# Token-routed gated expert layer followed by a top-two routed feed-forward layer

A Trainium2 kernel in Tile, and a series of changes to it. Each change is traced through the code, then its result is given.

The kernel sorts 2048 tokens by expert with counting matmuls and scans, which gives 13 passes of 128 rows and 4 passes made of four 32-row quarters. For each pass GpSimd gathers the rows by indirect DMA, SP loads the expert matrices at register-held offsets, TensorE runs `up` and `down`, and a second indirect DMA scatters the result to `out`. The normalised rows are transposed into `hT2`, and the feed-forward part computes its first layer with seven half-size products instead of eight, then the second layer, then gated sums over all tokens in `acc` and `accT`. Only rows 0 to 7 of `out` receive the feed-forward term, through the final product `o`. Most of the feed-forward work sits in generators that `step()` advances between passes and after them; the framework derives all semaphores from tile accesses, and the `bufs` of each pool, or of a tile call that names its own, limit how many tiles of a tag are live.

## The reference

~~~python
import numpy as np
import jax
import jax.numpy as jnp
def _softmax(x, axis=-1):
    return jax.nn.softmax(x, axis=axis)
def _gelu(x):
    return jax.nn.gelu(x, approximate=True)
def _silu(x):
    return jax.nn.silu(x)
def _sigmoid(x):
    return jax.nn.sigmoid(x)
def _layernorm(x, axis=-1, eps=1e-05):
    m = jnp.mean(x, axis=axis, keepdims=True)
    v = jnp.var(x, axis=axis, keepdims=True)
    return (x - m) / jnp.sqrt(v + eps)
def _scatter_add(tgt, idx, src, axis=0):
    return tgt.at[idx].add(src)
def _segment_sum(src, seg, n):
    return jax.ops.segment_sum(src, seg, n)
kernel_name = 'mk_flamingo_gated_d1_seqx_r4_244abd'
def setup_inputs(seed: int=0):
    np.random.seed(seed)
    _w = jnp.asarray
    def _rec_inputs():
        import jax
        import jax.numpy as jnp
        _rk = jax.random.key(seed)
        x = -0.000125 + 0.9999 * jax.random.normal(jax.random.fold_in(_rk, 1), (4, 512, 512), jnp.float32)
        _lenS = 512 - jax.random.randint(jax.random.fold_in(_rk, 7), (4,), 0, max(1, 512 // 4) + 1, jnp.int32)
        _lenS2 = 512 - jax.random.randint(jax.random.fold_in(_rk, 8), (4,), 0, max(1, 512 // 4) + 1, jnp.int32)
        itok_BxS_13_99985 = jax.random.randint(jax.random.fold_in(_rk, 11), (4, 512), 13, 99986, jnp.int32)
        _ctx_2048P = jax.random.normal(jax.random.fold_in(_rk, 12), (4, 16, 512), jnp.float32)
        _ctx_2048c = jax.random.dirichlet(jax.random.fold_in(_rk, 512), 0.3 * jnp.ones((16,), jnp.float32), (4, 512))
        _ctx_2048t = jnp.einsum('bsk,bkd->bsd', _ctx_2048c, _ctx_2048P)
        _ctx_2048t = _ctx_2048t * jax.lax.rsqrt(jnp.mean(jnp.square(_ctx_2048t)) + 1e-12) * 0.953939
        ctx_2048 = 6.82029e-06 + 0.0200006 * (_ctx_2048t + 0.3 * jax.random.normal(jax.random.fold_in(_rk, 612), (4, 512, 512), jnp.float32))
        _g = jax.random.normal(jax.random.fold_in(_rk, 9001), (2, 1), jnp.float32)
        _g = jnp.sign(_g) * jnp.maximum(jnp.abs(_g), 1.0) + (_g == 0) * 1.0
        g_xattn = _g[0]
        g_ffn = _g[1]
        return (x, itok_BxS_13_99985, ctx_2048, g_xattn, g_ffn)
    x, itok_BxS_13_99985, ctx_2048, g_xattn, g_ffn = _rec_inputs()
    def _L0_xattn_setup():
        import jax, jax.numpy as jnp
        import numpy as np
        B, S, D = (4, 1024, 512)
        E = 4
        F = 2048 // E
        VOCAB = 25000
        key = jax.random.key(seed)
        k1, k2, k3, k4, k5 = jax.random.split(key, 5)
        hidden_states = jax.random.normal(k1, (B, S, D), dtype=jnp.float32)
        token_ids = jax.random.randint(k2, (B, S), 0, VOCAB, dtype=jnp.int64)
        Wg = jax.random.normal(k3, (E, F, D), dtype=jnp.float32) * 0.02
        Wu = jax.random.normal(k4, (E, F, D), dtype=jnp.float32) * 0.02
        Wd = jax.random.normal(k5, (E, D, F), dtype=jnp.float32) * 0.02
        return {'hidden_states': hidden_states, 'token_ids': token_ids, 'Wg': Wg, 'Wu': Wu, 'Wd': Wd}
    _L0_xattn_all = _L0_xattn_setup()
    _L0_xattn_in = {k: v for k, v in _L0_xattn_all.items() if k in ()}
    del _L0_xattn_all
    def _L0_ffn_setup():
        import jax, jax.numpy as jnp
        import numpy as np
        TOP_K = 2
        key = jax.random.key(seed)
        ks = jax.random.split(key, 5)
        B, S, D, INTER, E = (4, 512, 512, 512, 8)
        x = jax.random.normal(ks[0], (B, S, D), dtype=jnp.float32)
        w1 = jax.random.normal(ks[1], (INTER, D), dtype=jnp.float32) * (1.0 / np.sqrt(D))
        w3 = jax.random.normal(ks[2], (INTER, INTER), dtype=jnp.float32) * (1.0 / np.sqrt(INTER))
        w2 = jax.random.normal(ks[3], (D, INTER), dtype=jnp.float32) * (1.0 / np.sqrt(INTER))
        wr = jax.random.normal(ks[4], (E, D), dtype=jnp.float32) * (1.0 / np.sqrt(D))
        return {'x': x, 'w1': w1, 'w3': w3, 'w2': w2, 'wr': wr}
    _L0_ffn_all = _L0_ffn_setup()
    _L0_ffn_in = {k: v for k, v in _L0_ffn_all.items() if k in ('w1', 'w3', 'w2', 'wr')}
    del _L0_ffn_all
    return {'x': x, 'itok_BxS_13_99985': itok_BxS_13_99985, 'ctx_2048': ctx_2048, 'g_xattn': g_xattn, 'g_ffn': g_ffn, 'L0_ffn_w1': _L0_ffn_in['w1'], 'L0_ffn_w3': _L0_ffn_in['w3'], 'L0_ffn_w2': _L0_ffn_in['w2'], 'L0_ffn_wr': _L0_ffn_in['wr']}
def reference(x, itok_BxS_13_99985, ctx_2048, g_xattn, g_ffn, L0_ffn_w1, L0_ffn_w3, L0_ffn_w2, L0_ffn_wr):
    import jax
    import jax.numpy as jnp
    def _L0_xattn_ref(hidden_states, token_ids, Wg, Wu, Wd):
        import jax, jax.numpy as jnp
        import numpy as np
        B, S, D = (4, 1024, 512)
        E = 4
        F = 2048 // E
        VOCAB = 25000
        tokens_per_expert = VOCAB // E
        tid = jnp.clip(token_ids, 0, VOCAB - 1)
        expert_ids = jnp.minimum(tid // tokens_per_expert, E - 1)
        out = jnp.zeros_like(hidden_states)
        for e in range(E):
            g = jax.nn.silu(jnp.einsum('bsd,fd->bsf', hidden_states, Wg[e]))
            u = jnp.einsum('bsd,fd->bsf', hidden_states, Wu[e])
            y = jnp.einsum('bsf,df->bsd', g * u, Wd[e])
            out = jnp.where((expert_ids == e)[..., None], y, out)
        return out
    def _L0_ffn_ref(x, w1, w3, w2, wr):
        import jax, jax.numpy as jnp
        import numpy as np
        TOP_K = 2
        B, S, D = x.shape
        xr = x.reshape(-1, D)
        route_probs = jax.nn.softmax(xr @ wr.T, axis=-1)
        routes_k, indices_k = jax.lax.top_k(route_probs, TOP_K)
        gates = routes_k / jnp.sum(routes_k, axis=-1, keepdims=True)
        h = jax.nn.silu(xr @ w1.T)
        h = jax.nn.silu(h @ w3.T)
        h = h @ w2.T
        out = jnp.zeros_like(xr)
        for k in range(TOP_K):
            out = out.at[indices_k[:, k]].add(gates[:, k:k + 1] * h)
        return out.reshape(B, S, D)
    x = x + jnp.tanh(g_xattn[0]) * _L0_xattn_ref(_layernorm(x, axis=-1), itok_BxS_13_99985, ctx_2048, ctx_2048, ctx_2048)
    x = x + jnp.tanh(g_ffn[0]) * _L0_ffn_ref(_layernorm(x, axis=-1), L0_ffn_w1, L0_ffn_w3, L0_ffn_w2, L0_ffn_wr)
    return x
~~~

## The kernel

This version passes the check below.

~~~python
from contextlib import ExitStack
import concourse.bass as bass
import concourse.tile as tile
from concourse import mybir
from concourse.masks import make_identity
from concourse._compat import with_exitstack
F32 = mybir.dt.float32
BF16 = mybir.dt.bfloat16
F16 = mybir.dt.float16
I32 = mybir.dt.int32
I16 = mybir.dt.int16
AF = mybir.ActivationFunctionType
ALU = mybir.AluOpType
AX = mybir.AxisListType
SP = mybir.EngineType.SP
ACT = mybir.EngineType.Activation
P = 128
EPS = 1e-5
BOUNDS = (6250.0, 12500.0, 18750.0)
@with_exitstack
def tile_gated_moe_ffn(
    ctx: ExitStack,
    tc: tile.TileContext,
    x: bass.AP,
    ids: bass.AP,
    ctxT: bass.AP,
    g_xattn: bass.AP,
    g_ffn: bass.AP,
    w1T: bass.AP,
    w3T: bass.AP,
    w2T: bass.AP,
    wrT: bass.AP,
    out: bass.AP,
):
    nc = tc.nc
    NT, D = x.shape
    E = ctxT.shape[0] // D
    NR = 8
    Q = wrT.shape[1]
    KC = D // P
    NJ = NT // P
    NP = NJ + 1
    NF = NJ - (E - 1)
    G = P // Q
    assert E == 4 and G == 4
    TB = 1024
    NB = NT // TB
    HB = TB // 2
    TT = HB // P
    assert NB == 2 and KC == 4
    const = ctx.enter_context(tc.tile_pool(name="const", bufs=1))
    mp = ctx.enter_context(tc.tile_pool(name="mp", bufs=7))
    xp = ctx.enter_context(tc.tile_pool(name="xp", bufs=5))
    work = ctx.enter_context(tc.tile_pool(name="work", bufs=3))
    small = ctx.enter_context(tc.tile_pool(name="small", bufs=4))
    ps_mm = ctx.enter_context(tc.tile_pool(name="ps_mm", bufs=2, space=bass.MemoryType.PSUM))
    ps_x = ctx.enter_context(tc.tile_pool(name="ps_x", bufs=2, space=bass.MemoryType.PSUM))
    ps_y = ctx.enter_context(tc.tile_pool(name="ps_y", bufs=1, space=bass.MemoryType.PSUM))
    ps_tp = ctx.enter_context(tc.tile_pool(name="ps_tp", bufs=2, space=bass.MemoryType.PSUM))
    ps_acc = ctx.enter_context(tc.tile_pool(name="ps_acc", bufs=1, space=bass.MemoryType.PSUM))
    positions = ExitStack()
    pos = positions.enter_context(tc.tile_pool(name="pos", bufs=1))
    on_the_way = {
        "lane", "atlane12", "atlane4", "passes", "what", "place", "over", "rank_in", "incl",
        "keep", "cum", "hot", "before", "later", "stepped", "behind", "ones", "place0", "number",
        "idt", "pad", "psum", "padded", "lanes", "inpass",
    }
    def ct_(shape, dtype, name):
        if name in on_the_way:
            return pos.tile(list(shape), dtype, tag=name, name=name)
        return const.tile(list(shape), dtype, tag=name, name=name)
    idt = ct_([P, NJ], I32, "idt")
    nc.sync.dma_start(idt, ids)
    gates = ct_([P, 2], F32, "gates")
    def load_w(src, name):
        w = ct_([P, KC, src.shape[1]], F32, name)
        nc.sync.dma_start(w, src.rearrange("(k p) f -> p k f", p=P))
        return w
    cum = ct_([P, E + 1, NJ], BF16, "cum")
    nc.vector.memset(cum[:, 0, :], 1.0)
    nc.vector.memset(cum[:, E, :], 0.0)
    ones = ct_([P, P], BF16, "ones")
    nc.vector.memset(ones, 1.0)
    keep = ct_([P, E, NJ], F32, "keep")
    nc.vector.memset(keep, 1.0)
    nc.vector.memset(keep[:, :, 0:1], 0.0)
    ones_f = ct_([P, 2 * E], F32, "ones_f")
    nc.vector.memset(ones_f, 1.0)
    extra = ct_([P, 2, E], F32, "extra")
    nc.vector.memset(extra[:, 0, :], 0.0)
    nc.vector.memset(extra[:, 1, :], float(Q - 1))
    whole = ct_([P, 2, E], I32, "whole")
    nc.vector.memset(whole[:, 0, :], -P)
    nc.vector.memset(whole[:, 1, :], -Q)
    cut = ct_([P, 2 * E + 1], F32, "cut")
    nc.vector.memset(cut, 0.0)
    bounds = ct_([P, E - 1], F32, "bounds")
    for e in range(1, E):
        nc.vector.memset(bounds[:, e - 1 : e], BOUNDS[e - 1])
    steps = ct_([P, 2 * E - 1], F32, "steps")
    nc.vector.memset(steps, float(D))
    nc.vector.memset(steps[:, E - 1 : E], float(-(E - 1) * D))
    before = ct_([P, P], BF16, "before")
    nc.gpsimd.memset(before, -1.0)
    nc.gpsimd.affine_select(
        out=before, in_=before, pattern=[[-1, P]], compare_op=ALU.is_ge,
        fill=0.0, base=0, channel_multiplier=1,
    )
    H = 12
    lane = ct_([P, P, H], I16, "lane")
    nc.gpsimd.iota(lane, pattern=[[1, P], [0, H]], base=0, channel_multiplier=0)
    passes = ct_([P, NP, NJ], I16, "passes")
    nc.gpsimd.iota(passes, pattern=[[P, NP], [0, NJ]], base=0, channel_multiplier=0)
    number = ct_([P, NJ], F16, "number")
    nc.gpsimd.iota(
        number, pattern=[[1, NJ]], base=1, channel_multiplier=NJ,
        allow_small_or_imprecise_dtypes=True,
    )
    NU = NF + (NP - NF) * G
    place0 = ct_([P, NU], F32, "place0")
    nc.gpsimd.iota(
        place0[:, 0:NF], pattern=[[P, NF]], base=0, channel_multiplier=0,
        allow_small_or_imprecise_dtypes=True,
    )
    nc.gpsimd.iota(
        place0[:, NF:NU], pattern=[[Q, NU - NF]], base=NF * P, channel_multiplier=0,
        allow_small_or_imprecise_dtypes=True,
    )
    ident = ct_([P, P], F32, "ident")
    make_identity(nc, ident)
    rank = ct_([P, TT, NR], F32, "rank")
    for e in range(NR):
        nc.gpsimd.memset(rank[:, :, e : e + 1], float(NR - e))
    tg = ct_([P, 2], F32, "tg")
    nc.scalar.activation(tg, ones_f[:, 0:2], AF.Silu)
    nc.vector.tensor_tensor(
        cum[:, 1:E, :],
        idt.unsqueeze(1).to_broadcast([P, E - 1, NJ]),
        bounds.unsqueeze(2).to_broadcast([P, E - 1, NJ]),
        ALU.is_ge,
    )
    hot = ct_([P, E, NJ], BF16, "hot")
    nc.vector.tensor_sub(hot, cum[:, 0:E, :], cum[:, 1 : E + 1, :])
    cnt = ps_mm.tile([P, 2, E, NJ], F32, tag="mm", name="cnt")
    nc.tensor.matmul(cnt[:, 0], ones, hot, start=True, stop=True)
    nc.tensor.matmul(cnt[:, 1], before, hot, start=True, stop=True)
    idle = ps_mm.tile([P, D], F32, tag="mm", name="idle")
    def busy(n):
        for _ in range(n):
            nc.tensor.matmul(idle, ones, ones.unsqueeze(1).to_broadcast([P, D // P, P]), start=True, stop=True)
    busy(10)
    incl = ct_([P, E, NJ], F32, "incl")
    nc.vector.tensor_tensor_scan(
        incl.rearrange("p e j -> p (e j)"),
        keep.rearrange("p e j -> p (e j)"),
        cnt[:, 0].rearrange("p e j -> p (e j)"),
        0.0, ALU.mult, ALU.add,
    )
    num = ct_([P, 2, E], I32, "num")
    nc.vector.tensor_tensor(
        num, incl[:, :, NJ - 1].unsqueeze(1).to_broadcast([P, 2, E]), extra, ALU.add
    )
    size = ct_([P, 3, E], I32, "size")
    nc.vector.tensor_tensor(size[:, 0:3:2, :], num, whole, ALU.bitwise_and)
    nc.vector.tensor_sub(size[:, 1, :], size[:, 2, :], size[:, 0, :])
    def wide(a):
        return a.unsqueeze(2).to_broadcast([P, E, NJ])
    rank_in = ct_([P, E, NJ], F32, "rank_in")
    nc.vector.tensor_add(rank_in, incl, cnt[:, 1])
    nc.vector.tensor_tensor_scan(
        cut[:, 1 : 2 * E + 1], ones_f, size[:, 0:2, :].rearrange("p h e -> p (h e)"),
        0.0, ALU.mult, ALU.add,
    )
    over = ct_([P, E, NJ], F32, "over")
    nc.vector.tensor_tensor(over, rank_in, wide(size[:, 0, :]), ALU.is_ge)
    jump = ct_([P, E], F32, "jump")
    nc.vector.tensor_sub(jump, cut[:, E : 2 * E], cut[:, 1 : E + 1])
    place = ct_([P, E, NJ], F32, "place")
    nc.vector.tensor_tensor(place, rank_in, wide(cut[:, 0:E]), ALU.add)
    nc.vector.tensor_tensor(over, over, wide(jump), ALU.mult)
    start = ct_([P, 2 * E - 1], F32, "start")
    nc.vector.scalar_tensor_tensor(start, cut[:, 1 : 2 * E], 0.0, steps, ALU.is_le, ALU.mult)
    nc.vector.tensor_add(place, place, over)
    which0 = ct_([P, 1], I32, "which0")
    with nc.allow_low_precision("whole numbers below 4096"):
        nc.vector.tensor_reduce(which0, start, AX.X, ALU.add)
    nc.vector.tensor_mul(place, place, hot)
    padded = ct_([P, NJ], I16, "padded")
    with nc.allow_low_precision("whole numbers below 4096"):
        nc.vector.tensor_reduce(padded, place.rearrange("p e j -> p j e"), AX.X, ALU.add)
    lanes = ct_([P, NJ], I16, "lanes")
    nc.vector.tensor_single_scalar(lanes, padded, P - 1, op=ALU.bitwise_and)
    inpass = ct_([P, NJ], I16, "inpass")
    nc.vector.tensor_single_scalar(inpass, padded, -P, op=ALU.bitwise_and)
    atlane = [ct_([P, P, n], F16, f"atlane{n}") for n in (H, NJ - H)]
    def at_lane(h):
        j, n = (0, H) if h == 0 else (H, NJ - H)
        return nc.vector.tensor_tensor(
            atlane[h],
            lane[:, :, 0:n],
            lanes[:, j : j + n].unsqueeze(1).to_broadcast([P, P, n]),
            ALU.is_equal,
        )
    at_lane(0)
    what = ct_([P, NP, NJ], F16, "what")
    nc.vector.tensor_tensor(
        what, passes, inpass.unsqueeze(1).to_broadcast([P, NP, NJ]), ALU.is_equal
    )
    nc.vector.tensor_tensor(
        what, what, number.unsqueeze(1).to_broadcast([P, NP, NJ]), ALU.mult
    )
    at_lane(1)
    tok = ps_x.tile([P, NP], F32, tag="x", name="tok")
    for j in range(NJ):
        nc.tensor.matmul(
            tok, atlane[j // H][:, :, j % H], what[:, :, j], start=(j == 0), stop=(j == NJ - 1)
        )
    which = ct_([P, NU], I32, "which")
    later = ct_([P, 2 * E, NU], F32, "later")
    stepped = ct_([P, 2 * E - 1, NU], F32, "stepped")
    busy(21)
    from_row = ct_([P, NP], I32, "from_row")
    nc.vector.tensor_scalar(from_row, tok, -1.0, 0.0, ALU.add, ALU.max)
    nc.vector.tensor_tensor(
        later,
        place0.unsqueeze(1).to_broadcast([P, 2 * E, NU]),
        cut[:, 1 : 2 * E + 1].unsqueeze(2).to_broadcast([P, 2 * E, NU]),
        ALU.is_ge,
    )
    nc.vector.tensor_tensor(
        stepped,
        later[:, 0 : 2 * E - 1],
        steps.unsqueeze(2).to_broadcast([P, 2 * E - 1, NU]),
        ALU.mult,
    )
    with nc.allow_low_precision("whole numbers below 4096"):
        nc.vector.tensor_reduce(which, stepped.rearrange("p e n -> p n e"), AX.X, ALU.add)
    first = ct_([P, NU - NF], I32, "first")
    to_row = ct_([P, NP], I32, "to_row")
    def row_tables():
        pad = ct_([P, NP], F32, "pad")
        nc.vector.tensor_scalar(pad, tok, 1.0, float(4 * NT), ALU.is_lt, ALU.mult)
        nc.vector.scalar_tensor_tensor(to_row, tok, -1.0, pad, ALU.add, ALU.add)
        pads = ct_([P, E], F32, "pads")
        nc.vector.tensor_sub(pads, size[:, 2, :], num[:, 0, :])
        behind = ct_([P, E, NU - NF], F32, "behind")
        nc.vector.tensor_tensor(
            behind,
            later[:, E : 2 * E, NF:NU],
            pads.unsqueeze(2).to_broadcast([P, E, NU - NF]),
            ALU.mult,
        )
        psum = ct_([P, NU - NF], F32, "psum")
        nc.vector.tensor_reduce(psum, behind.rearrange("p e n -> p n e"), AX.X, ALU.add)
        nc.vector.tensor_sub(psum, place0[:, NF:NU], psum)
        nc.vector.tensor_scalar(
            first, psum, float(-(NB - 1) * TB), float(TB), ALU.add, ALU.min
        )
    hT2 = [ct_([P, KC, TB + (Q if b == NB - 1 else 0)], F32, f"hT2_{b}") for b in range(NB)]
    s1 = ct_([P, KC, TB], F32, "s1")
    acc = ps_acc.tile([P, D], F32, tag="acc", name="acc")
    accT = ps_acc.tile([P, KC, NR], F32, tag="acc", name="accT")
    aT = ct_([P, KC, Q], F32, "aT")
    nc.gpsimd.memset(aT, 0.0)
    x_first = ct_([P, P], F32, "x_first")
    nc.gpsimd.memset(x_first, 0.0)
    def moments(xt, name):
        st = small.tile([P, 6], F32, tag="st", name=f"st_{name}")
        nc.vector.bn_stats(st, xt)
        mv = small.tile([P, 2], F32, tag="mv", name=f"mv_{name}")
        nc.vector.bn_aggr(mv, st)
        return mv
    def inverse_roots(mvs_, names):
        n = range(len(names))
        def new(tag):
            return [small.tile([P, 1], F32, tag=tag, name=f"{tag}_{name}") for name in names]
        v, r, q, w, rs = new("v"), new("r"), new("q"), new("w"), new("rs")
        for i in n:
            nc.vector.tensor_scalar_add(v[i], mvs_[i][:, 1:2], EPS)
        for i in n:
            nc.vector.tensor_scalar(
                r[i].bitcast(I32), v[i].bitcast(I32), -0.5, float(0x5F3759DF), ALU.mult, ALU.add
            )
        for i in n:
            nc.vector.scalar_tensor_tensor(q[i], r[i], v[i], r[i], ALU.mult, ALU.mult)
        for i in n:
            nc.vector.tensor_scalar(w[i], q[i], 0.375, -1.25, ALU.mult, ALU.add)
        for i in n:
            nc.vector.tensor_scalar(w[i], w[i], q[i], 1.875, ALU.mult, ALU.add)
        for i in n:
            nc.vector.tensor_mul(r[i], r[i], w[i])
        for i in n:
            nc.vector.scalar_tensor_tensor(q[i], r[i], v[i], r[i], ALU.mult, ALU.mult)
        for i in n:
            nc.vector.tensor_scalar(q[i], q[i], -0.5, 1.5, ALU.mult, ALU.add)
        for i in n:
            nc.vector.tensor_mul(rs[i], r[i], q[i])
        return rs
    def transposed(h, name):
        tp = ps_tp.tile([P, KC * P], F32, tag="tp", name=f"tp_{name}")
        for k in range(KC):
            nc.tensor.transpose(tp[:, k * P : (k + 1) * P], h[:, k * P : (k + 1) * P], ident)
        return tp
    order = [0, 1, 2, 3, 4, 5, NF, 6, 7, 8, NF + 1, 9, 10, NF + 2, 11, 12, NF + 3]
    assert sorted(order) == list(range(NP))
    xs, x1s, mvs, rss, hs, hTs, gTs, gs, hs2, mats = {}, {}, {}, {}, {}, {}, {}, {}, {}, {}
    def gather(p):
        xt = xp.tile([P, D], F32, tag="x", name=f"x_{p}")
        nc.gpsimd.indirect_dma_start(
            out=xt,
            out_offset=None,
            in_=x,
            in_offset=bass.IndirectOffsetOnAxis(ap=from_row[:, p : p + 1], axis=0),
        )
        xs[p] = xt
    def centre(p):
        mvs[p] = moments(xs[p], f"a{p}")
        hs[p] = work.tile([P, D], F32, tag="h", bufs=4, name=f"h_a{p}")
        nc.vector.tensor_scalar(hs[p], xs[p], mvs[p][:, 0:1], None, ALU.subtract)
    def scale(*ps):
        for p, rs in zip(ps, inverse_roots([mvs.pop(p) for p in ps], [f"a{p}" for p in ps])):
            rss[p] = rs
    def turn_in(p):
        tp = transposed(hs.pop(p), f"a{p}")
        hTs[p] = work.tile([P, KC * P], F32, tag="hT", bufs=2, name=f"hT_{p}")
        nc.scalar.copy(hTs[p], tp)
    def first_in(p):
        st = small.tile([P, 6], F32, tag="st", name=f"st_a{p}")
        nc.vector.bn_stats(st, xs[p])
        mvs[p] = small.tile([P, 2], F32, tag="mv", name=f"mv_a{p}")
        nc.vector.bn_aggr(mvs[p], st)
        hTs[p] = work.tile([P, KC * P], F32, tag="hT", bufs=2, name=f"hT_{p}")
        n = D // 2
        for i in range(2):
            h = work.tile([P, n], F32, tag="h", bufs=4, name=f"h_a{p}_{i}")
            nc.vector.tensor_scalar(
                h, xs[p][:, i * n : (i + 1) * n], mvs[p][:, 0:1], None, ALU.subtract
            )
            tp = ps_tp.tile([P, n], F32, tag="tp", name=f"tp_a{p}_{i}")
            for k in range(n // P):
                nc.tensor.transpose(tp[:, k * P : (k + 1) * P], h[:, k * P : (k + 1) * P], ident)
            nc.scalar.copy(hTs[p][:, i * n : (i + 1) * n], tp)
    def load(p):
        n0, n = (p, 1) if p < NF else (NF + (p - NF) * G, G)
        mats[p] = []
        for i in range(n0, n0 + n):
            at = nc.values_load(
                look_up(i),
                engines=[SP],
                min_val=0,
                max_val=(E - 1) * D,
                skip_runtime_bounds_check_because="an expert's number, times D",
            )
            m = mp.tile([P, KC, D], F32, tag="m", name=f"m_{i}")
            nc.sync.dma_start(m, ctxT[bass.ds(at, D), :].rearrange("(k p) f -> p k f", p=P))
            mats[p].append(m)
    def expert_product(out_ps, lhs, p, inside=None):
        n = P // len(mats[p])
        for k in range(KC):
            if k == KC - 1 and inside is not None:
                inside()
            for i, m in enumerate(mats[p]):
                nc.tensor.matmul(
                    out_ps[i * n : (i + 1) * n, :],
                    lhs[:, k * P + i * n : k * P + (i + 1) * n],
                    m[:, k, :],
                    start=(k == 0),
                    stop=(k == KC - 1),
                )
    def up(p, inside=None):
        z = ps_mm.tile([P, D], F32, tag="mm", name=f"z_{p}")
        expert_product(z, hTs.pop(p), p, inside)
        g = work.tile([P, D], F32, tag="g", bufs=2, name=f"g_{p}")
        rs = rss.pop(p)
        nc.scalar.activation(g, z, AF.Silu, scale=rs)
        nc.vector.scalar_tensor_tensor(g, z, rs, g, ALU.mult, ALU.mult)
        gs[p] = g
    def turn_mid(p):
        tp = transposed(gs.pop(p), f"g{p}")
        gT = work.tile([P, KC * P], F32, tag="gT", bufs=2, name=f"gT_{p}")
        nc.scalar.copy(gT, tp)
        gTs[p] = gT
    def down(p):
        y = ps_mm.tile([P, D], F32, tag="mm", name=f"y_{p}")
        expert_product(y, gTs.pop(p), p)
        mats.pop(p)
        xt = xs.pop(p)
        nc.vector.scalar_tensor_tensor(xt, y, tg[:, 0:1], xt, ALU.mult, ALU.add)
        nc.gpsimd.indirect_dma_start(
            out=out,
            out_offset=bass.IndirectOffsetOnAxis(ap=to_row[:, p : p + 1], axis=0),
            in_=xt,
            in_offset=None,
            bounds_check=NT - 1,
            oob_is_err=False,
        )
        x1s[p] = xt
    def norms(p_in, p_out):
        if p_out is None:
            return
        xt = x1s.pop(p_out)
        mv = [moments(xt, f"f{p_out}")]
        names = [f"f{p_out}"]
        if p_in is not None:
            mv.append(mvs.pop(p_in))
            names.append(f"a{p_in}")
        rs = inverse_roots(mv, names)
        h = work.tile([P, D], F32, tag="h", bufs=4, name=f"h_f{p_out}")
        nc.vector.tensor_scalar(h, xt, mv[0][:, 0:1], rs[0], ALU.subtract, ALU.mult)
        hs2[p_out] = h
        if p_in is not None:
            rss[p_in] = rs[-1]
    def turn_out(p):
        tp = transposed(hs2.pop(p), f"f{p}").rearrange("p (k t) -> p k t", k=KC)
        if p < NF:
            b, t = divmod(p, TB // P)
            nc.scalar.copy(hT2[b][:, :, t * P : (t + 1) * P], tp)
            return
        for i in range(G):
            n = (p - NF) * G + i
            place = NF * P + n * Q - (NB - 1) * TB
            at = nc.values_load(
                first[0:1, n : n + 1],
                engines=[ACT],
                min_val=min(place - E * (Q - 1), TB),
                max_val=min(place, TB),
                skip_runtime_bounds_check_because="its place less at most E (Q - 1) pads, at most TB",
            )
            nc.scalar.copy(hT2[NB - 1][:, :, bass.ds(at, Q)], tp[:, :, i * Q : (i + 1) * Q])
    def route(b, lt):
        def st(name, shape=(P, TT, NR)):
            return small.tile(list(shape), F32, tag=name, name=f"{name}_{b}")
        def wide(a):
            return a.unsqueeze(2).to_broadcast([P, TT, NR])
        def first_max(src, i):
            mx = st(f"mx{i}", (P, TT))
            nc.vector.tensor_reduce(mx, src, AX.X, ALU.max)
            oh = st(f"oh{i}")
            nc.vector.tensor_tensor(oh, src, wide(mx), ALU.is_equal)
            nc.vector.tensor_mul(oh, oh, rank)
            rk = st(f"rk{i}", (P, TT))
            nc.vector.tensor_reduce(rk, oh, AX.X, ALU.max)
            nc.vector.tensor_tensor(oh, oh, wide(rk), ALU.is_equal)
            return mx, oh
        l1 = lt[:, :, 0:NR]
        m1, oh1 = first_max(l1, 1)
        l2 = st("l2")
        nc.vector.scalar_tensor_tensor(l2, oh1, -1e30, l1, ALU.mult, ALU.add)
        m2, oh2 = first_max(l2, 2)
        d = st("d", (P, TT))
        nc.vector.tensor_sub(d, m1, m2)
        half = st("half", (P, TT))
        nc.scalar.activation(half, d, AF.Tanh, scale=0.5)
        p1 = st("p1", (P, TT))
        nc.vector.tensor_scalar(p1, half, 0.5, 0.5, ALU.mult, ALU.add)
        p2 = st("p2", (P, TT))
        nc.vector.tensor_scalar(p2, half, -0.5, 0.5, ALU.mult, ALU.add)
        g = small.tile([P, TT, Q], F32, tag="g", bufs=2, name=f"g_{b}")
        nc.gpsimd.memset(g, 0.0)
        nc.vector.tensor_tensor(oh1, oh1, wide(p1), ALU.mult)
        nc.vector.tensor_tensor(oh2, oh2, wide(p2), ALU.mult)
        nc.vector.tensor_add(g[:, :, 0:NR], oh1, oh2)
        return g
    def sums_of_w1():
        h = D // 2
        a11, a12 = w1[:, 0:2, 0:h], w1[:, 2:4, 0:h]
        a21, a22 = w1[:, 0:2, h:D], w1[:, 2:4, h:D]
        ss = [ffp.tile([P, 2, h], F32, tag=f"S{i}", name=f"S{i}") for i in range(1, 5)]
        w1_sums.extend((a11, a12, a22, ss))
        nc.vector.tensor_add(ss[0], a21, a22)
        yield
        nc.vector.tensor_sub(ss[1], ss[0], a11)
        yield
        nc.vector.tensor_sub(ss[2], a11, a21)
        yield
        nc.vector.tensor_sub(ss[3], a12, ss[1])
        yield
    def sums_of_hT(b):
        lgs = [logits(b, half) for half in range(2)]
        b11, b12 = hT2[b][:, 0:2, 0:HB], hT2[b][:, 0:2, HB:TB]
        b21, b22 = hT2[b][:, 2:4, 0:HB], hT2[b][:, 2:4, HB:TB]
        ts = [ffp.tile([P, 2, HB], F32, tag=f"T{i}", name=f"T{i}_{b}") for i in range(1, 5)]
        nc.vector.tensor_sub(ts[0], b12, b11)
        lts[b] = [turned(b, half, lg) for half, lg in enumerate(lgs)]
        nc.vector.tensor_sub(ts[1], b22, ts[0])
        nc.vector.tensor_sub(ts[2], b22, b12)
        nc.vector.tensor_sub(ts[3], b21, ts[1])
        return b11, b21, b22, ts
    def first_layer(b):
        a11, a12, a22, (sa1, sa2, sa3, sa4) = w1_sums
        b11, b21, b22, (t1, t2, t3, t4) = hT_sums[b]
        xs_, c1s, u2s, ys, c7s = {}, {}, {}, {}, {}
        late = []
        def product(out_ps, a, bb, c, start):
            for k in range(2):
                nc.tensor.matmul(
                    out_ps,
                    a[:, k, c * P : (c + 1) * P],
                    bb[:, k, :],
                    start=start and k == 0,
                    stop=k == 1,
                    skip_group_check=True,
                )
        def kept(ps, name, c):
            t = ffp.tile([P, HB], F32, tag=name, name=f"{name}_{b}_{c}")
            nc.scalar.copy(t, ps)
            return t
        def active(m, half, ps, other=None):
            to = s1[:, m, half * HB : (half + 1) * HB]
            if other is not None:
                nc.vector.tensor_add(to, ps, other)
                late.append(to)
            else:
                nc.scalar.activation(to, ps, AF.Silu)
        def catch_up():
            for to in late:
                nc.scalar.activation(to, to, AF.Silu)
            late.clear()
        def p1(c):
            xs_[c] = ps_x.tile([P, HB], F32, tag="x", name=f"X_{b}_{c}")
            product(xs_[c], a11, b11, c, True)
            c1s[c] = kept(xs_[c], "c1", c)
        def p2(c):
            z = ps_mm.tile([P, HB], F32, tag="mm", name=f"Z_{b}_{c}")
            product(z, a12, b21, c, True)
            active(c, 0, z, c1s.pop(c))
        def p6(c):
            product(xs_[c], sa2, t2, c, False)
            u2s[c] = kept(xs_[c], "u2", c)
        def p7(c):
            ys[c] = ps_y.tile([P, HB], F32, tag="y", name=f"Y_{b}_{c}")
            product(ys[c], sa3, t3, c, True)
            c7s[c] = kept(ys[c], "c7", c)
        def p5(c):
            product(xs_[c], sa1, t1, c, False)
            active(2 + c, 1, xs_[c], c7s.pop(c))
        def p4(c):
            product(ys[c], a22, t4, c, False)
            active(2 + c, 0, ys.pop(c), u2s.pop(c))
        def p3(c):
            product(xs_[c], sa4, b22, c, False)
            active(c, 1, xs_.pop(c))
        todo = [
            (p1, 0), (p2, 0), (p1, 1), (p2, 1), (p6, 0), (p7, 0), (p5, 0),
            (p4, 0), (p3, 0), (p6, 1), (p7, 1), (p5, 1), (p4, 1), (p3, 1),
        ]
        for i, (f, c) in enumerate(todo):
            f(c)
            if i % 2 == 1:
                yield
                catch_up()
    def logits(b, half):
        lg = ps_x.tile([P, P], F32, tag="x", name=f"lg_{b}_{half}")
        for k in range(KC):
            cols = hT2[b][:, k, half * HB : (half + 1) * HB].rearrange("p (t c) -> p t c", t=TT)
            for i in range(P // Q):
                nc.tensor.matmul(
                    lg[i * Q : (i + 1) * Q, :],
                    wr[:, k, :],
                    cols[:, :, i * Q : (i + 1) * Q],
                    start=(k == 0),
                    stop=(k == KC - 1),
                )
        return lg
    def turned(b, half, lg):
        lt = small.tile([P, TT, Q], F32, tag="lt", bufs=2, name=f"lt_{b}_{half}")
        nc.vector.transpose(lt.rearrange("p t q -> p (t q)"), lg)
        return lt
    def ffn(b):
        yield from first_layer(b)
        for half in range(2):
            yield from second_layer(2 * b + half, route(2 * b + half, lts[b][half]))
    NH = 2 * NB
    def second_layer(b, g):
        c_b = b % 2 * HB
        def gated(t, half=None):
            c0, n = (0, D) if half is None else (half * D // 2, D // 2)
            v = ps_mm.tile([P, n], F32, tag="mm", name=f"v_{b}_{t}_{c0}")
            for k in range(KC):
                nc.tensor.matmul(
                    v,
                    s1[:, k, c_b + t * P : c_b + (t + 1) * P],
                    w3[:, k, c0 : c0 + n],
                    start=(k == 0),
                    stop=(k == KC - 1),
                )
            s2 = work.tile([P, n], F32, tag="s2", bufs=5, name=f"s2_{b}_{t}_{c0}")
            nc.scalar.activation(s2, v, AF.Silu)
            return s2
        def add(t, s2):
            nc.tensor.matmul(
                acc[t * Q : (t + 1) * Q, :],
                g[:, t, :],
                s2,
                start=(b == 0),
                stop=(b == NH - 1 if t < TT - 2 else b == NH - 2),
            )
        def pay():
            for f, t, s2 in owed:
                f(t, s2)
            owed.clear()
        def add_turned(t, k, s2):
            nc.tensor.matmul(
                accT[:, k, :],
                s2,
                g[:, t, 0:NR],
                start=(t == TT - 2 and k == 0),
                stop=(t == TT - 1 and k == KC - 1),
                skip_group_check=True,
            )
        s2s = []
        if b < NH - 1:
            for t in range(TT):
                s2s.append(gated(t))
                if t == 0:
                    pay()
                yield
            owed.extend((add, t, s2s[t]) for t in range(TT))
            return
        for t in range(TT - 1):
            s2s.append(gated(t))
            if t == 0:
                pay()
            yield
        for t in range(TT - 2):
            add(t, s2s[t])
        a = work.tile([P, D], F32, tag="g", bufs=2, name="a")
        nc.scalar.copy(a, acc)
        half0 = gated(TT - 1, 0)
        for k in range(KC):
            add_turned(TT - 2, k, s2s[TT - 2][:, k * P : (k + 1) * P])
        tp = transposed(a, "sum")
        nc.vector.tensor_reduce(
            aT[:, :, 0:NR],
            tp.rearrange("p (k t q) -> p k q t", k=KC, t=TT)[:, :, 0:NR, :],
            AX.X,
            ALU.add,
        )
        def finish(i, s2):
            n = KC // 2
            for k in range(n):
                add_turned(TT - 1, i * n + k, s2[:, k * P : (k + 1) * P])
            ks = slice(i * n, (i + 1) * n)
            nc.vector.tensor_add(aT[:, ks, 0:NR], aT[:, ks, 0:NR], accT[:, ks, :])
        finish(0, half0)
        half1 = gated(TT - 1, 1)
        out_product(0, KC // 2)
        finish(1, half1)
    o = []
    def out_product(i0, i1):
        if not o:
            o.append(ps_mm.tile([P, P], F32, tag="mm", name="o"))
        for i in range(i0, i1):
            for k in range(KC):
                nc.tensor.matmul(
                    o[0][k * Q : (k + 1) * Q, :],
                    aT[:, i, :],
                    w2[:, i, k * P : (k + 1) * P],
                    start=(i == 0),
                    stop=(i == KC - 1),
                )
    SHORT = 1
    last = {b: max(i for i, p in enumerate(order) if min(p // (TB // P), NB - 1) == b) for b in range(NB)}
    running, hT_sums, lts, w1_sums = [], {}, {}, []
    def step():
        if running:
            r = next(running[0], 0)
            if r == 0:
                running.pop(0)
            if r in (0, SHORT):
                step()
    row_tables()
    positions.close()
    ffp = ctx.enter_context(tc.tile_pool(name="ffp", bufs=1))
    held = ct_([P, NU], I32, "held")
    def look_up(i):
        return which0[0:1, :] if i == order[0] else held[0:1, i : i + 1]
    load(order[0])
    gather(order[0])
    one = slice(order[1], order[1] + 1)
    nc.gpsimd.tensor_copy(held[0:1, one], which[0:1, one])
    load(order[1])
    for i in range(1, 5):
        gather(order[i])
    rest = slice(order[1] + 1, NU)
    nc.gpsimd.tensor_copy(held[0:1, rest], which[0:1, rest])
    first_in(order[0])
    scale(order[0])
    centre(order[1])
    scale(order[1])
    load(order[2])
    nc.sync.dma_start(gates[:, 0:1], g_xattn.to_broadcast([P, 1]))
    nc.sync.dma_start(gates[:, 1:2], g_ffn.to_broadcast([P, 1]))
    load(order[3])
    up(order[0], inside=lambda: turn_in(order[1]))
    centre(order[2])
    scale(order[2])
    up(order[1], inside=lambda: turn_mid(order[0]))
    turn_in(order[2])
    centre(order[3])
    nc.scalar.activation(tg, gates, AF.Tanh)
    down(order[0])
    turn_mid(order[1])
    norms(order[3], order[0])
    load(order[4])
    summing = sums_of_w1()
    owed = []
    for i in range(2, NP + 2):
        if i < NP:
            up(order[i])
        if i + 1 < NP:
            turn_in(order[i + 1])
        if i + 2 < NP:
            centre(order[i + 2])
        if i + 3 < NP:
            gather(order[i + 3])
            load(order[i + 3])
        if i <= NP:
            down(order[i - 1])
        turn_out(order[i - 2])
        if i <= NP:
            norms(order[i + 2] if i + 2 < NP else None, order[i - 1])
        step()
        if i > NP:
            step()
        if 5 <= i < 9:
            next(summing)
        if i == 2:
            w1 = load_w(w1T, "w1")
            wr = load_w(wrT, "wr")
        if i == 7:
            w3 = load_w(w3T, "w3")
            w2 = load_w(w2T, "w2")
        if i < NP:
            turn_mid(order[i])
        for b in range(NB):
            if last[b] == i - 2:
                hT_sums[b] = sums_of_hT(b)
                running.append(ffn(b))
        if last[0] != i - 2:
            step()
    fetched = False
    while running:
        step()
        if not fetched and len(running) == 1:
            for k in range(KC):
                nc.sync.dma_start(x_first[k * Q : k * Q + NR, :], out[0:NR, k * P : (k + 1) * P])
            fetched = True
    out_product(KC // 2, KC)
    ob = work.tile([P, P], F32, tag="ob", bufs=1, name="ob")
    nc.vector.scalar_tensor_tensor(ob, o[0], tg[:, 1:2], x_first, ALU.mult, ALU.add)
    for k in range(KC):
        eng = nc.sync if k % 2 == 0 else nc.scalar
        eng.dma_start(out[0:NR, k * P : (k + 1) * P], ob[k * Q : k * Q + NR, :])
def kernel(
    x, itok_BxS_13_99985, ctx_2048, g_xattn, g_ffn, L0_ffn_w1, L0_ffn_w3, L0_ffn_w2, L0_ffn_wr
):
    import numpy as np
    import concourse.bacc as bacc
    from concourse.bass_utils import run_bass_kernel_spmd
    x = np.asarray(x)
    B, S, D = x.shape
    c = np.asarray(ctx_2048)
    given = {
        "x": x.reshape(B * S, D),
        "ids": np.asarray(itok_BxS_13_99985).reshape(P, -1),
        "ctxT": c.transpose(0, 2, 1).reshape(-1, D),
        "g_xattn": np.asarray(g_xattn).reshape(1, 1),
        "g_ffn": np.asarray(g_ffn).reshape(1, 1),
        "w1T": np.asarray(L0_ffn_w1).T,
        "w3T": np.asarray(L0_ffn_w3).T,
        "w2T": np.asarray(L0_ffn_w2).T,
        "wrT": np.pad(np.asarray(L0_ffn_wr).T, ((0, 0), (0, 32 - len(L0_ffn_wr)))),
    }
    nc = bacc.Bacc("TRN2", target_bir_lowering=False, num_devices=1)
    arrays, args = {}, []
    for name, a in given.items():
        a = np.ascontiguousarray(a)
        arrays[f"in_{name}_dram"] = a
        args.append(
            nc.dram_tensor(
                f"in_{name}_dram", a.shape, mybir.dt.from_np(a.dtype), kind="ExternalInput"
            ).ap()
        )
    args.append(nc.dram_tensor("out_0_dram", (B * S, D), F32, kind="ExternalOutput").ap())
    with tile.TileContext(nc) as tc, tc.manual_schedule():
        tile_gated_moe_ffn(tc, *args)
    r = run_bass_kernel_spmd(nc, [arrays], core_ids=[0])
    return np.asarray(r.results[0]["out_0_dram"]).reshape(B, S, D)
~~~

## The check

Each version is built for the chip and then run in the instruction-level simulator with its race detector on. The run must end, and the outputs must be finite and agree with the reference within bounds. A version can fail by a data race (a PSUM bank conflict among them), a semaphore race, a deadlock, NaN or inf, wrong values, a read of memory that it has not written, or a refusal by the build. The simulator fills memory that was never written with NaN and refuses most reads of bytes that still belong to an earlier tile. Tile gives a tile its slot at its first write; tiles of one tag take their slots in the order in which the code first writes them, while other ready work may be reordered; a deadlock over slots is found when the kernel is built.

## Change 1, to the kernel above

This one passes the check and is taken as given; a later change starts from it.

~~~diff
--- before.py
+++ after.py
@@ -496,7 +496,7 @@
                 nc.tensor.matmul(
                     out_ps,
                     a[:, k, c * P : (c + 1) * P],
-                    bb[:, k, :],
+                    bb[:, k],
                     start=start and k == 0,
                     stop=k == 1,
                     skip_group_check=True,
~~~

## Change 2, on top of change 1

~~~diff
--- before.py
+++ after.py
@@ -53,6 +53,7 @@
     xp = ctx.enter_context(tc.tile_pool(name="xp", bufs=5))
     work = ctx.enter_context(tc.tile_pool(name="work", bufs=3))
     small = ctx.enter_context(tc.tile_pool(name="small", bufs=4))
+    dram = ctx.enter_context(tc.tile_pool(name="dram", bufs=1, space=bass.MemoryType.DRAM))
     ps_mm = ctx.enter_context(tc.tile_pool(name="ps_mm", bufs=2, space=bass.MemoryType.PSUM))
     ps_x = ctx.enter_context(tc.tile_pool(name="ps_x", bufs=2, space=bass.MemoryType.PSUM))
     ps_y = ctx.enter_context(tc.tile_pool(name="ps_y", bufs=1, space=bass.MemoryType.PSUM))
@@ -254,9 +255,16 @@
         nc.vector.tensor_reduce(psum, behind.rearrange("p e n -> p n e"), AX.X, ALU.add)
         nc.vector.tensor_sub(psum, place0[:, NF:NU], psum)
         nc.vector.tensor_scalar(
-            first, psum, float(-(NB - 1) * TB), float(TB), ALU.add, ALU.min
+            first, psum, float(-NS * P), float(HB), ALU.add, ALU.min
         )
-    hT2 = [ct_([P, KC, TB + (Q if b == NB - 1 else 0)], F32, f"hT2_{b}") for b in range(NB)]
+    NS = NF // 4 * 4
+    assert NS == (NB * 2 - 1) * TT and E * (Q - 1) <= NF * P - NS * P
+    hT2 = [ct_([P, G, KC, P], F32, f"hT2_{b}") for b in range(NB * 2 - 1)]
+    hT2.append(ct_([P, KC, HB + Q], F32, "hT2_last"))
+    def inputs(b):
+        if b < NB * 2 - 1:
+            return hT2[b].rearrange("p g k c -> p k g c")
+        return hT2[b][:, :, 0:HB].rearrange("p k (g c) -> p k g c", g=TT)
     s1 = ct_([P, KC, TB], F32, "s1")
     acc = ps_acc.tile([P, D], F32, tag="acc", name="acc")
     accT = ps_acc.tile([P, KC, NR], F32, tag="acc", name="accT")
@@ -410,23 +418,43 @@
         hs2[p_out] = h
         if p_in is not None:
             rss[p_in] = rs[-1]
+    def set_turned(p):
+        b, i = divmod(p, 4)
+        place = hT2[b]
+        h = hs2.pop(p)
+        nc.vector.transpose(
+            place.rearrange("p q k (i t) -> p k q i t", i=4)[:, :, :, i, :],
+            h.rearrange("p (k q t) -> p k q t", k=KC, q=4),
+        )
+        if i == 3:
+            copy = dram.tile([P, 4, KC * P], F32, tag=f"copy{b}", name=f"copy_{b}")
+            nc.sync.dma_start(copy, place.rearrange("p q k c -> p q (k c)"))
+            turning.append((place, copy))
+    def fetch_turned():
+        for place, copy in turning:
+            for q in range(4):
+                nc.sync.dma_start(
+                    place[q * Q : (q + 1) * Q].rearrange("f g k c -> f g (k c)"),
+                    copy[:, q, :].rearrange("(g f) c -> f g c", g=4),
+                )
+        turning.clear()
     def turn_out(p):
         tp = transposed(hs2.pop(p), f"f{p}").rearrange("p (k t) -> p k t", k=KC)
         if p < NF:
-            b, t = divmod(p, TB // P)
-            nc.scalar.copy(hT2[b][:, :, t * P : (t + 1) * P], tp)
+            t = p - NS
+            nc.scalar.copy(hT2[-1][:, :, t * P : (t + 1) * P], tp)
             return
         for i in range(G):
             n = (p - NF) * G + i
-            place = NF * P + n * Q - (NB - 1) * TB
+            place = (NF - NS) * P + n * Q
             at = nc.values_load(
                 first[0:1, n : n + 1],
                 engines=[ACT],
-                min_val=min(place - E * (Q - 1), TB),
-                max_val=min(place, TB),
-                skip_runtime_bounds_check_because="its place less at most E (Q - 1) pads, at most TB",
+                min_val=min(place - E * (Q - 1), HB),
+                max_val=min(place, HB),
+                skip_runtime_bounds_check_because="its place less at most E (Q - 1) pads, at most HB",
             )
-            nc.scalar.copy(hT2[NB - 1][:, :, bass.ds(at, Q)], tp[:, :, i * Q : (i + 1) * Q])
+            nc.scalar.copy(hT2[-1][:, :, bass.ds(at, Q)], tp[:, :, i * Q : (i + 1) * Q])
     def route(b, lt):
         def st(name, shape=(P, TT, NR)):
             return small.tile(list(shape), F32, tag=name, name=f"{name}_{b}")
@@ -477,9 +505,11 @@
         yield
     def sums_of_hT(b):
         lgs = [logits(b, half) for half in range(2)]
-        b11, b12 = hT2[b][:, 0:2, 0:HB], hT2[b][:, 0:2, HB:TB]
-        b21, b22 = hT2[b][:, 2:4, 0:HB], hT2[b][:, 2:4, HB:TB]
-        ts = [ffp.tile([P, 2, HB], F32, tag=f"T{i}", name=f"T{i}_{b}") for i in range(1, 5)]
+        left, right = inputs(2 * b), inputs(2 * b + 1)
+        b11, b12, b21, b22 = left[:, 0:2], right[:, 0:2], left[:, 2:4], right[:, 2:4]
+        ts = [
+            ffp.tile([P, 2, TT, P], F32, tag=f"T{i}", name=f"T{i}_{b}") for i in range(1, 5)
+        ]
         nc.vector.tensor_sub(ts[0], b12, b11)
         lts[b] = [turned(b, half, lg) for half, lg in enumerate(lgs)]
         nc.vector.tensor_sub(ts[1], b22, ts[0])
@@ -552,7 +582,7 @@
     def logits(b, half):
         lg = ps_x.tile([P, P], F32, tag="x", name=f"lg_{b}_{half}")
         for k in range(KC):
-            cols = hT2[b][:, k, half * HB : (half + 1) * HB].rearrange("p (t c) -> p t c", t=TT)
+            cols = inputs(2 * b + half)[:, k]
             for i in range(P // Q):
                 nc.tensor.matmul(
                     lg[i * Q : (i + 1) * Q, :],
@@ -661,7 +691,7 @@
                 )
     SHORT = 1
     last = {b: max(i for i, p in enumerate(order) if min(p // (TB // P), NB - 1) == b) for b in range(NB)}
-    running, hT_sums, lts, w1_sums = [], {}, {}, []
+    running, hT_sums, lts, w1_sums, turning = [], {}, {}, [], []
     def step():
         if running:
             r = next(running[0], 0)
@@ -703,6 +733,8 @@
     turn_mid(order[1])
     norms(order[3], order[0])
     load(order[4])
+    fetch_turned()
+    set_turned(order[0])
     summing = sums_of_w1()
     owed = []
     for i in range(2, NP + 2):
@@ -717,9 +749,13 @@
             load(order[i + 3])
         if i <= NP:
             down(order[i - 1])
-        turn_out(order[i - 2])
+        if order[i - 2] >= NS:
+            turn_out(order[i - 2])
         if i <= NP:
             norms(order[i + 2] if i + 2 < NP else None, order[i - 1])
+            fetch_turned()
+            if order[i - 1] < NS:
+                set_turned(order[i - 1])
         step()
         if i > NP:
             step()
@@ -734,11 +770,10 @@
         if i < NP:
             turn_mid(order[i])
         for b in range(NB):
-            if last[b] == i - 2:
+            if last[b] + 2 + (b == 0) == i:
                 hT_sums[b] = sums_of_hT(b)
                 running.append(ffn(b))
-        if last[0] != i - 2:
-            step()
+        step()
     fetched = False
     while running:
         step()
~~~

The change splits `hT2` into four half-blocks and turns the first three by vector transposes and a DRAM round trip instead of PE transposes. Two things are to be checked: whether `set_turned` and `fetch_turned` together put feature `k * P + p` of every token in partition `p`, and whether every refill of `hT2[b]` is issued before `sums_of_hT` reads it at its new iteration.

`set_turned(p)` takes pass `4b + i`. The Trainium skill (VectorE: DVE Perf Modes) says the vector transpose works in 32×32 blocks, so lane `32g + r`, feature `128k + 32q + f` lands in partition `32g + f` at `[q, k, 32i + r]`. `copy` keeps that layout. `fetch_turned` fills `place[q * Q : (q + 1) * Q]` from `copy[:, q, :]` split as `(g f)`, so partition `32q + f` gets it at `[g, k, 32i + r]`. That partition holds feature `128k + 32q + f`, as required. Tokens come in another order, but `logits` and the products read the same `inputs` view and `acc` sums over tokens.

`set_turned(order[0])` stands before the loop, and iteration `i` turns `order[i - 1]` when that is below `NS` = 12. Passes 3, 7 and 11 sit at 3, 8 and 14 in `order`, so stores are issued at i = 4, 9, 15 and fetches at 5, 10, 16, each ordered behind its store by the shared tiles. `sums_of_hT(0)` comes at 8 + 2 + 1 = 11 and `sums_of_hT(1)` at 18, after `turn_out` of pass 16. Every refill precedes its reader.

Verdict: it passes the check.

Result: the version passed the check.

## Change 3, on top of change 2

~~~diff
--- before.py
+++ after.py
@@ -520,13 +520,12 @@
         a11, a12, a22, (sa1, sa2, sa3, sa4) = w1_sums
         b11, b21, b22, (t1, t2, t3, t4) = hT_sums[b]
         xs_, c1s, u2s, ys, c7s = {}, {}, {}, {}, {}
-        late = []
         def product(out_ps, a, bb, c, start):
             for k in range(2):
                 nc.tensor.matmul(
                     out_ps,
                     a[:, k, c * P : (c + 1) * P],
-                    bb[:, k],
+                    bb[:, k, :],
                     start=start and k == 0,
                     stop=k == 1,
                     skip_group_check=True,
@@ -539,13 +538,8 @@
             to = s1[:, m, half * HB : (half + 1) * HB]
             if other is not None:
                 nc.vector.tensor_add(to, ps, other)
-                late.append(to)
-            else:
-                nc.scalar.activation(to, ps, AF.Silu)
-        def catch_up():
-            for to in late:
-                nc.scalar.activation(to, to, AF.Silu)
-            late.clear()
+                ps = to
+            nc.scalar.activation(to, ps, AF.Silu)
         def p1(c):
             xs_[c] = ps_x.tile([P, HB], F32, tag="x", name=f"X_{b}_{c}")
             product(xs_[c], a11, b11, c, True)
@@ -578,7 +572,6 @@
             f(c)
             if i % 2 == 1:
                 yield
-                catch_up()
     def logits(b, half):
         lg = ps_x.tile([P, P], F32, tag="x", name=f"lg_{b}_{half}")
         for k in range(KC):
~~~

The change removes `late` and `catch_up`, so `active` applies Silu right after the add, and writes the moving operand as `bb[:, k, :]`. Two things are to be checked: whether `bb[:, k, :]` on a four-dimensional `bb` covers all `TT` groups of `P` columns, and whether each in-place Silu on `s1` runs after its `tensor_add` and before `second_layer` reads it.

The views `b11`, `b21` and `b22` are cut from `inputs` with shape `[P, 2, TT, P]`, and the `T` tiles are allocated with the same four dimensions. The three indices of `bb[:, k, :]` take all partitions, one `k` and all four groups; the last dimension is not indexed and stays whole. A product therefore streams 4 × 128 = 512 columns, group by group, into an `out_ps` of `HB` = 512 columns.

`p2`, `p5` and `p4` pass an `other`: `tensor_add` writes `to`, and the next statement's Silu reads and writes `to`, so the overlap on `s1` makes the scalar engine wait for the vector engine. The add's second input, `c1`, `c7` or `u2`, is copied out by `p1`, `p7` or `p6`, earlier in `todo`, so no wait points forward. With `p3`, the targets `(c, 0)`, `(2 + c, 1)`, `(2 + c, 0)` and `(c, 1)` cover the eight pieces of `s1` once each. `ffn` enters `second_layer` only when `first_layer(b)` is exhausted, so its matmuls are issued after every Silu and depend on it.

Verdict: it passes the check.

Result: the version passed the check.

## Change 4, on top of change 2

~~~diff
--- before.py
+++ after.py
@@ -441,8 +441,7 @@
     def turn_out(p):
         tp = transposed(hs2.pop(p), f"f{p}").rearrange("p (k t) -> p k t", k=KC)
         if p < NF:
-            t = p - NS
-            nc.scalar.copy(hT2[-1][:, :, t * P : (t + 1) * P], tp)
+            nc.scalar.copy(hT2[-1][:, :, (p - NS) * P : (p - NS + 1) * P], tp)
             return
         for i in range(G):
             n = (p - NF) * G + i
@@ -493,7 +492,8 @@
         h = D // 2
         a11, a12 = w1[:, 0:2, 0:h], w1[:, 2:4, 0:h]
         a21, a22 = w1[:, 0:2, h:D], w1[:, 2:4, h:D]
-        ss = [ffp.tile([P, 2, h], F32, tag=f"S{i}", name=f"S{i}") for i in range(1, 5)]
+        ss = [ffp.tile([P, 2, h], F32, tag=f"S{i}", name=f"S{i}") for i in (1, 2, 4)]
+        ss.insert(2, a21)
         w1_sums.extend((a11, a12, a22, ss))
         nc.vector.tensor_add(ss[0], a21, a22)
         yield
~~~

The change drops the `S3` tile and puts the slice `a21` of `w1` in its place in `ss`, and it inlines `t` in `turn_out`. Two things are to be checked: whether every read that needs the original `a21` precedes the `tensor_sub` that writes `ss[2]`, and whether `ss` after the insert still unpacks in `first_layer` as the sums `sa1` to `sa4`.

`a21` is `w1[:, 0:2, h:D]`, and `next(summing)` runs at i = 5 to 8, one sum each. At 5 `ss[0]` reads `a21` and `a22`; at 6 `ss[1]` reads `ss[0]` and `a11`; at 7 `tensor_sub(ss[2], a11, a21)` reads `a21` and overwrites it; at 8 `ss[3]` reads `a12` and `ss[1]`. The Trainium skill (VectorE: DVE Perf Modes) places the overlap hazard in two-port modes, which a two-tensor instruction does not have, and here input and output coincide element for element. `a11`, `a12` and `a22` are the other three quarters of `w1`, untouched. The original `a21` has no reader after 7.

The list starts as S1, S2, S4; `ss.insert(2, a21)` makes it S1, S2, `a21`, S4 before `w1_sums.extend`. `first_layer`, begun at i = 11, unpacks `sa3` as the `[P, 2, 256]` slice holding `a11 - a21`, and `p7` slices two `k` and two blocks of 128 columns from it. In `turn_out` only pass 12 meets the inlined slice, which is columns 0 to 127.

Verdict: it passes the check.

Result: the version passed the check.

## Change 5, on top of change 2

~~~diff
--- before.py
+++ after.py
@@ -73,6 +73,8 @@
     idt = ct_([P, NJ], I32, "idt")
     nc.sync.dma_start(idt, ids)
     gates = ct_([P, 2], F32, "gates")
+    nc.scalar.dma_start(gates[:, 0:1], g_xattn.to_broadcast([P, 1]))
+    nc.scalar.dma_start(gates[:, 1:2], g_ffn.to_broadcast([P, 1]))
     def load_w(src, name):
         w = ct_([P, KC, src.shape[1]], F32, name)
         nc.sync.dma_start(w, src.rearrange("(k p) f -> p k f", p=P))
@@ -133,7 +135,7 @@
     for e in range(NR):
         nc.gpsimd.memset(rank[:, :, e : e + 1], float(NR - e))
     tg = ct_([P, 2], F32, "tg")
-    nc.scalar.activation(tg, ones_f[:, 0:2], AF.Silu)
+    nc.scalar.activation(tg, gates, AF.Tanh)
     nc.vector.tensor_tensor(
         cum[:, 1:E, :],
         idt.unsqueeze(1).to_broadcast([P, E - 1, NJ]),
@@ -145,10 +147,10 @@
     cnt = ps_mm.tile([P, 2, E, NJ], F32, tag="mm", name="cnt")
     nc.tensor.matmul(cnt[:, 0], ones, hot, start=True, stop=True)
     nc.tensor.matmul(cnt[:, 1], before, hot, start=True, stop=True)
-    idle = ps_mm.tile([P, D], F32, tag="mm", name="idle")
+    idle = ps_mm.tile([P, TB], F32, tag="mm", name="idle")
     def busy(n):
         for _ in range(n):
-            nc.tensor.matmul(idle, ones, ones.unsqueeze(1).to_broadcast([P, D // P, P]), start=True, stop=True)
+            nc.tensor.matmul(idle, ones, ones.unsqueeze(1).to_broadcast([P, TB // P, P]), start=True, stop=True)
     busy(10)
     incl = ct_([P, E, NJ], F32, "incl")
     nc.vector.tensor_tensor_scan(
@@ -211,7 +213,7 @@
         what, what, number.unsqueeze(1).to_broadcast([P, NP, NJ]), ALU.mult
     )
     at_lane(1)
-    tok = ps_x.tile([P, NP], F32, tag="x", name="tok")
+    tok = ps_mm.tile([P, NP], F32, tag="mm", name="tok")
     for j in range(NJ):
         nc.tensor.matmul(
             tok, atlane[j // H][:, :, j % H], what[:, :, j], start=(j == 0), stop=(j == NJ - 1)
~~~

The change adds early loads of `gates` with an early Tanh into `tg`, widens `idle` and its matmuls to `TB` columns, and moves `tok` to `ps_mm`. Two things are to be checked: whether the columns one matmul writes to `idle` fit a PSUM bank and the pools fit PSUM, and whether `tok` gets an `mm` slot that no pending reader of `cnt` or writer of `idle` holds.

`idle` is now `[P, TB]` in fp32, 1024 × 4 = 4096 bytes per partition. The Trainium skill (PSUM — Partial Sum Buffer) gives eight banks of 2 KiB and one bank per matmul output, so each `busy` matmul spans two banks. All `mm` tiles share two slots sized to the largest, so `ps_mm` goes from two banks to 2 × 2 = 4. `ps_x` takes 2 and `ps_y` 1, which makes seven. `ps_tp` needs two banks for its two `[P, KC * P]` slots and finds one; with `ps_acc` the pools want ten banks of eight.

`tok` enters `ps_mm` as the third `mm` tile. The readers of `cnt`, the `incl` scan and the `rank_in` add, both stand above it, so `tok` takes that slot while `idle` keeps the other through `busy(21)`. This place holds, and `ps_x` stays at two banks because `X` and `lg` tiles still use it.

Tiles are symbolic while the code is traced and get addresses only when the pools are placed. The overfull PSUM therefore stops the build at `ps_tp`, and the over-wide matmul is never run.

Verdict: the build refuses it.

Result: the version was refused by the build.

~~~text
ValueError: Not enough space for pool "ps_tp" with 4 kb per partition, max_allocated=0 in MemoryType.PSUM. There was 1 banks left
  Pool allocated at kernel.py:60
  line 824, in kernel: tile_gated_moe_ffn(tc, *args)
~~~

## Change 6, to the kernel above

~~~diff
--- before.py
+++ after.py
@@ -144,10 +144,10 @@
     cnt = ps_mm.tile([P, 2, E, NJ], F32, tag="mm", name="cnt")
     nc.tensor.matmul(cnt[:, 0], ones, hot, start=True, stop=True)
     nc.tensor.matmul(cnt[:, 1], before, hot, start=True, stop=True)
-    idle = ps_mm.tile([P, D], F32, tag="mm", name="idle")
+    idle = ps_mm.tile([P, TB], F32, tag="mm", name="idle")
     def busy(n):
         for _ in range(n):
-            nc.tensor.matmul(idle, ones, ones.unsqueeze(1).to_broadcast([P, D // P, P]), start=True, stop=True)
+            nc.tensor.matmul(idle, ones, ones.unsqueeze(1).to_broadcast([P, TB // P, P]), start=True, stop=True)
     busy(10)
     incl = ct_([P, E, NJ], F32, "incl")
     nc.vector.tensor_tensor_scan(
@@ -210,7 +210,7 @@
         what, what, number.unsqueeze(1).to_broadcast([P, NP, NJ]), ALU.mult
     )
     at_lane(1)
-    tok = ps_x.tile([P, NP], F32, tag="x", name="tok")
+    tok = ps_mm.tile([P, NP], F32, tag="mm", name="tok")
     for j in range(NJ):
         nc.tensor.matmul(
             tok, atlane[j // H][:, :, j % H], what[:, :, j], start=(j == 0), stop=(j == NJ - 1)
@@ -218,23 +218,28 @@
     which = ct_([P, NU], I32, "which")
     later = ct_([P, 2 * E, NU], F32, "later")
     stepped = ct_([P, 2 * E - 1, NU], F32, "stepped")
+    def matrix_table(n0, n1):
+        n = n1 - n0
+        nc.vector.tensor_tensor(
+            later[:, :, n0:n1],
+            place0[:, n0:n1].unsqueeze(1).to_broadcast([P, 2 * E, n]),
+            cut[:, 1 : 2 * E + 1].unsqueeze(2).to_broadcast([P, 2 * E, n]),
+            ALU.is_ge,
+        )
+        nc.vector.tensor_tensor(
+            stepped[:, :, n0:n1],
+            later[:, 0 : 2 * E - 1, n0:n1],
+            steps.unsqueeze(2).to_broadcast([P, 2 * E - 1, n]),
+            ALU.mult,
+        )
+        with nc.allow_low_precision("whole numbers below 4096"):
+            nc.vector.tensor_reduce(
+                which[:, n0:n1], stepped[:, :, n0:n1].rearrange("p e n -> p n e"), AX.X, ALU.add
+            )
     busy(21)
     from_row = ct_([P, NP], I32, "from_row")
     nc.vector.tensor_scalar(from_row, tok, -1.0, 0.0, ALU.add, ALU.max)
-    nc.vector.tensor_tensor(
-        later,
-        place0.unsqueeze(1).to_broadcast([P, 2 * E, NU]),
-        cut[:, 1 : 2 * E + 1].unsqueeze(2).to_broadcast([P, 2 * E, NU]),
-        ALU.is_ge,
-    )
-    nc.vector.tensor_tensor(
-        stepped,
-        later[:, 0 : 2 * E - 1],
-        steps.unsqueeze(2).to_broadcast([P, 2 * E - 1, NU]),
-        ALU.mult,
-    )
-    with nc.allow_low_precision("whole numbers below 4096"):
-        nc.vector.tensor_reduce(which, stepped.rearrange("p e n -> p n e"), AX.X, ALU.add)
+    matrix_table(0, 2)
     first = ct_([P, NU - NF], I32, "first")
     to_row = ct_([P, NP], I32, "to_row")
     def row_tables():
@@ -256,6 +261,8 @@
         nc.vector.tensor_scalar(
             first, psum, float(-(NB - 1) * TB), float(TB), ALU.add, ALU.min
         )
+    positions.close()
+    ffp = ctx.enter_context(tc.tile_pool(name="ffp", bufs=1))
     hT2 = [ct_([P, KC, TB + (Q if b == NB - 1 else 0)], F32, f"hT2_{b}") for b in range(NB)]
     s1 = ct_([P, KC, TB], F32, "s1")
     acc = ps_acc.tile([P, D], F32, tag="acc", name="acc")
~~~

The change widens `idle` to `TB` columns, moves `tok` to `ps_mm`, computes the matrix table through `matrix_table(0, 2)`, and closes `positions` and opens `ffp` earlier. Two things are to be checked: whether the columns one matmul writes to `idle` fit a PSUM bank, and whether every column of `which` and `later` read by `held` and `row_tables` is written first, in a pool still open.

`idle` is now `[P, TB]` in fp32, 1024 × 4 = 4096 bytes per partition, while a PSUM bank holds 2048. Each `busy` matmul spans two banks, and the two `mm` slots, sized to the largest tile, take four banks. The PSUM pools then want 4 + 2 + 1 + 2 + 1 = 10 of eight. That is a fault, but one of placement, which comes after the code has been traced.

`matrix_table(0, 2)` writes columns 0 and 1 of `which` and `later`. `held[0:1, rest]` copies columns 2 to 28 of `which`, and `row_tables` reads columns 13 to 28 of `later`, all unwritten; the simulator would meet such reads when instructions run.

The pool decides earlier. The new `positions.close()` stands above the allocation of `hT2`, and `row_tables()` is called well below it. Its first statement is `pad = ct_([P, NP], F32, "pad")`. The name is in `on_the_way`, so `ct_` calls `pos.tile` on a pool that has been released. That call executes during tracing, ahead of placement and simulation, so the build stops there.

Verdict: the build refuses it.

Result: the version was refused by the build.

~~~text
AssertionError: assertion failed: !self.released
  line 794, in kernel: tile_gated_moe_ffn(tc, *args)
  line 679, in tile_gated_moe_ffn: row_tables()
  line 246, in row_tables: pad = ct_([P, NP], F32, "pad")
  line 70, in ct_: return pos.tile(list(shape), dtype, tag=name, name=name)
~~~
